# A change to a kernel

A Trainium2 kernel in raw Bass. Each change is traced through the code before it is run; then its result is given, and at the end why.

## The inputs

From the reference program:

~~~python
kernel_name = 'mk_seq_preln_d2_jaxref_r8_10a7f3'
~~~

The reference program's inputs, by name, type and shape:

~~~text
L0_attn_x: float32 [4, 512, 256]
L0_attn_Wq: float32 [256, 256]
L0_attn_Wk: float32 [256, 256]
L0_attn_Wv: float32 [256, 256]
L0_attn_Wo: float32 [256, 256]
L0_ffn_W_up: float32 [1024, 256]
L0_ffn_W_gate: float32 [1024, 256]
L0_ffn_W_down: float32 [256, 1024]
L1_attn_w_qkv: float32 [768, 256]
L1_attn_b_qkv: float32 [768]
L1_attn_w_out: float32 [256, 256]
L1_attn_b_out: float32 [256]
L1_ffn_gate_w: float32 [16, 256]
L1_ffn_gate_b: float32 [16]
L1_ffn_w1_shared: float32 [256, 176]
L1_ffn_w2_shared: float32 [176, 256]
L1_ffn_w3_shared: float32 [256, 176]
L1_ffn_w1_routed: float32 [16, 256, 176]
L1_ffn_w2_routed: float32 [16, 176, 256]
L1_ffn_w3_routed: float32 [16, 256, 176]
~~~

## The kernel

This version passes the check below. Parts that the changes do not touch are left out, as marked.

~~~python
from contextlib import ExitStack
import concourse.bass as bass
from concourse import mybir
ALU = mybir.AluOpType
ACT = mybir.ActivationFunctionType
F32 = mybir.dt.float32
F32R = mybir.dt.float32r
BF16 = mybir.dt.bfloat16
X = mybir.AxisListType.X
P = 128
D = 256
KH = D // P
B, T = 4, 512
TJ = T // P
NTOK = B * T
NH, HD = 16, 16
# ... lines 17 to 20 left out
FM = FF // P
NE, EH = 16, 176
HID = NE * EH
TOP_K = 4
PAIR = 2 * P
NPAIRS = 1 + HID // PAIR
GROUP = 16
NEG = -1.0e30
# ... lines 29 to 37 stand in the diff
ROUTER_PARTS = 7
ROUTER_PAIR = 1
LN0_AGGR = 4
LAG = 2
T_BANK, PO_BANK = 6, 7
LOGIT_BANK = PO_BANK
TURN_AT = ((0, 0), (1, 1), (2, 1), (3, 1))
def attention_order():
    order = []
    for s in range(-1, NP + LAG + 1):
# ... lines 48 to 52 left out
        for u in range(TJ):
            for place in range(3):
                for kind, p, at in turns:
                    if at == (u, place) and (kind == "turn_out" or 0 <= p < NP):
# ... lines 57 to 82 left out
def load_expert_step(sp, wstage, u, slot, w1, w3, w2, done):
    ats = [w1[:, bass.ts(u, PAIR)], w3[:, bass.ts(u, PAIR)], w2[bass.ts(u, PAIR), :]]
    for k in range(3):
        sp.dma_start(wstage[:, slot, k], ats[k].rearrange("(c p) n -> p c n", p=P)).then_inc(done, 16)
def layers(nc, x, wqkv0, wo0, w_up, w_gate, w_down, wqkv1, bqk1, bv1, wo1, bo1, gate_w, gate_b,
           w1, w3, w2, x3_d, routing_d, stage, below, absout, xt4, big, wstage, kept):
    with ExitStack() as ctx:
        def sb(name, shape, dt=F32):
            return ctx.enter_context(nc.sbuf_tensor(name, shape, dt))
        def sem(name):
            return ctx.enter_context(nc.semaphore(name))
        ps = ctx.enter_context(nc.psum_tensor("ps", [P, 8, 512], F32))
        wq0 = sb("wq0", [P, 2, KH, 3 * D], F32R)
        wo0s = sb("wo0s", [P, 2, KH, D], F32R)
        wq1 = sb("wq1", [P, 2, KH, 3 * D], F32R)
        wo1s = sb("wo1s", [P, 2, KH, D], F32R)
        gws = sb("gws", [P, 2, KH, NE], F32R)
        tup = sb("tup", [P, KH, FF], F32R)
        tgate = sb("tgate", [P, KH, FF], F32R)
# ... lines 102 to 110 left out
        bv = sb("bv", [P, 2])
        bo = sb("bo", [P, D])
        gb = sb("gb", [P, NE])
        ident = sb("ident", [P, P])
# ... lines 115 to 122 left out
        xt = sb("xt", [P, 2, KH, T], F32R)
        xt0 = sb("xt0", [P, 2, KH, T], F32R)
# ... lines 125 to 155 left out
        ptr = big[:, 4096:8192].rearrange("p (l m t) -> p l m t", l=2, m=TJ)
        q1 = qv[:, 0:2 * T].rearrange("p (a t) -> p a t", a=2)
        q2 = qv[:, 2 * T:4 * T].rearrange("p (a t) -> p a t", a=2)
        v1 = qv[:, :].rearrange("p (l j n) -> p l j n", l=2, j=TJ)
        gated = pt[:, 0]
        hid = pt[:, 1]
        p1 = pt[:, 0:2].rearrange("p a h t -> p (a h) t")
        def by_tokens(bank):
            return ps[:, bank].rearrange("p (k t) -> p k t", k=KH)
# ... lines 165 to 184 left out
        xt_psum = sem("xt_psum")
        xt_hi = sem("xt_hi")
        xt_lo = sem("xt_lo")
# ... lines 188 to 208 left out
        h_hi = sem("h_hi")
        h_lo = sem("h_lo")
        down_psum = sem("down_psum")
        x2_ready = sem("x2_ready")
        qk1_psum = sem("qk1_psum")
        qk1_hi = sem("qk1_hi")
        qk1_lo = sem("qk1_lo")
# ... lines 216 to 221 stand in the diff
        exp1_done = sem("exp1_done")
        ri1_done = sem("ri1_done")
        p1_ready = sem("p1_ready")
        pt1_psum = sem("pt1_psum")
        pt1_hi = sem("pt1_hi")
        pt1_lo = sem("pt1_lo")
        out1_psum = sem("out1_psum")
# ... lines 229 to 239 left out
        N_ROUTE = 8 + 2 * TJ
# ... lines 241 to 250 left out
        def _(sp):
            def load_weights(n):
                sp.dma_start(staged(n), loads[n].rearrange("(c p) n -> p c n", p=P)).then_inc(
                    w_loaded[n % 2], 16)
            sp.dma_start(xin[:], x[0:T, :].rearrange("(j p) n -> p j n", p=P)).then_inc(x_loaded, 16)
            load_weights(0)
            load_weights(1)
            sp.dma_start(bqk[:], bqk1).then_inc(bias_loaded, 16)
            sp.dma_start(bv[:], bv1).then_inc(bias_loaded, 16)
            sp.dma_start(bo[:], bo1.to_broadcast([P, D])).then_inc(bias_loaded, 16)
            sp.dma_start(gb[:], gate_b.to_broadcast([P, NE])).then_inc(bias_loaded, 16)
            sp.wait_ge(qkv0_split, 2)
            load_weights(2)
            for n in range(3, len(loads)):
                sp.wait_ge(split_end, n - 2)
                load_weights(n)
            def batch(b, more):
                x3_rows = x3_d[bass.ts(b, T), :].rearrange("(j p) n -> p j n", p=P)
                if more:
                    x_rows = x[bass.ts(b + 1, T), :].rearrange("(j p) n -> p j n", p=P)
                    sp.wait_ge(x1_ready, b * TJ + TJ)
                    sp.dma_start(xin[:], x_rows).then_inc(x_loaded, 16)
                sp.wait_ge(x3_ready, b * TJ + TJ)
                sp.dma_start(x3_rows, xres[:]).then_inc(x3_stored, 16)
# ... lines 275 to 281 stand in the diff
            sp.wait_ge(x3_stored, 16 * B)
        @block.gpsimd
        def _(pool):
            def rstd_of(count, k):
                for g in range(2):
                    tiles = slice(2 * g, 2 * g + 2)
                    pool.wait_ge(aggr_done[k], TJ * count - 2 + 2 * g)
                    pool.tensor_tensor(vareps[:, k, tiles], mv[:, k, tiles, 1], epsc[:, tiles], ALU.add)\
# ... lines 290 to 293 left out
            pool.memset(ident[:], 0.0).then_inc(const_zero, 1)
# ... lines 295 to 300 left out
            for m in (ident, identb):
# ... lines 302 to 318 left out
            def prepare_weights():
                parts = {1: wo0s, 2: wq1, 3: wo1s, 4: gws}
                for n, w in parts.items():
# ... lines 322 to 324 left out
                    pool.tensor_tensor(w[:, 1], staged(n), w[:, 0].bitcast(F32), ALU.subtract).then_inc(split_end, 1)
                for k in range(3):
                    pool.wait_ge(abs_summed, k + 1)
                    pool.partition_all_reduce(abstot[:, k:k + 1], abssum[:, k:k + 1], P,
                                              bass.bass_isa.ReduceOp.add).then_inc(scale_step, 1)
                    pool.wait_ge(scale_step, 4 * k + 1)
                    pool.tensor_scalar(tscale[:, k:k + 1], abstot[:, k:k + 1], 1.0 / (FF * D), TEPS,
                                       ALU.mult, ALU.add).then_inc(scale_step, 1)
                    pool.wait_ge(scale_step, 4 * k + 2)
                    pool.tensor_scalar(thalf[:, k:k + 1], tscale[:, k:k + 1], 0.5, 0.0,
                                       ALU.mult, ALU.add).then_inc(scale_step, 1)
                    pool.tensor_scalar(tnhalf[:, k:k + 1], tscale[:, k:k + 1], -0.5, 0.0,
                                       ALU.mult, ALU.add).then_inc(scale_step, 1)
# ... lines 338 to 347 left out
            def rest(b, more):
                rstd_of(b * 3 + 1, 1)
                for m in range(FM):
                    pool.wait_ge(hid_done, b * FM + m + 1)
                    pool.wait_ge(h_hi, b * FM + m + 1)
                    pool.tensor_tensor(hs[:, 1, m], hid[:, m % 2], hs[:, 0, m].bitcast(F32), ALU.subtract)\
                        .then_inc(h_lo, 1)
                    if m == LN0_AGGR and more:
                        rstd_of(b + 2, 0)
                rstd_of(b * 3 + 2, 1)
                pool.wait_ge(xn_ready[1], b * 12 + 2 * TJ)
# ... lines 359 to 365 stand in the diff
            pads()
            prepare_weights()
            pool.wait_ge(bias_loaded, 64)
            with pool.Fori(0, B - 1) as b:
                rest(b, True)
            rest(B - 1, False)
        @block.vector
        def _(dve):
# ... lines 374 to 380 left out
            def normalised(count, k, src):
                for j in range(TJ):
                    if j % 2 == 0:
                        dve.wait_ge(rstd_done[k], 2 * count - 1 + j // 2)
                    dve.tensor_scalar(xn[:, j], src[:, j], mv[:, k, j, 0:1], rstd[:, k, j:j + 1],
                                      ALU.subtract, ALU.mult).then_inc(xn_ready[k], 1)
            def tile_statistics(b, n, j, ready):
                dve.wait_ge(ready, b * TJ + j + 1)
# ... lines 389 to 403 stand in the diff
                dve.tensor_tensor(xt[:, 1, :, at], by_tokens(XT_BANK[t] + g), xt[:, 0, :, at].bitcast(F32),
                                  ALU.subtract).then_inc(xt_lo, 1)
            def low_halves0(b):
                for g in range(2):
                    at = slice(HALF * g, HALF * (g + 1))
                    dve.wait_ge(xt0_hi, b * 2 + g + 1)
                    dve.tensor_tensor(xt0[:, 1, :, at], by_tokens(XT0_BANK + g),
                                      xt0[:, 0, :, at].bitcast(F32), ALU.subtract).then_inc(xt0_lo, 1)
            def low_heads(b, j):
                dve.wait_ge(qk_hi, b * 8 + 2 * j + 2)
                bank = ps[:, 2 * (j % 2)].rearrange("p (h c) -> p h c", h=2 * NH)
                dve.tensor_tensor(qkt[:, j, 0:NH, Q_LO:Q_LO + HD], bank[:, 0:NH],
                                  qkt[:, j, 0:NH, 0:HD].bitcast(F32), ALU.subtract).then_inc(qk_lo, 1)
                dve.tensor_tensor(qkt[:, j, NH:2 * NH, K_LO:K_LO + HD], bank[:, NH:2 * NH],
                                  qkt[:, j, NH:2 * NH, 0:HD].bitcast(F32), ALU.subtract).then_inc(qk_lo, 1)
            def attention(b, first):
                for event in ORDER:
                    kind, p, u = event
                    if kind == "turn_k":
# ... lines 423 to 426 left out
                        if event == NORM3_AT and not first:
                            low_norm3(b - 1)
                    elif kind == "score":
# ... lines 430 to 434 left out
                        if u == TJ - 1:
# ... lines 436 to 439 left out
                            dve.tensor_tensor(qkt[:, :, 2 * p:2 * p + 2, AUX + 1], negm[:, p % 2],
                                              aux.bitcast(F32), ALU.subtract).then_inc(m_ready, 1)
                        if first and (p, u) in TERNARY_AT:
# ... lines 443 to 445 left out
                            dve.scalar_tensor_tensor(w[:, :, :].rearrange("p c n -> p (c n)"), stage[:, (UP + k) % 2],
                                                     thalf[:, k:k + 1], below[:, k % 2], ALU.is_gt, ALU.subtract)\
                                .then_inc(split_end, 1)
                        if not first and p >= ROUTER_PAIR and TJ * (p - ROUTER_PAIR) + u < ROUTER_PARTS:
# ... lines 450 to 460 left out
                    if event == Z_AT:
                        low_half(b, XT_Z, 0)
                low_half(b, XT_Z, 1)
                if not first:
                    dve.wait_ge(x3_stored, b * 16)
                for j in range(TJ):
                    dve.wait_ge(attn_psum, b * TJ + j + 1)
                    dve.tensor_tensor(xres[:, j], ps[:, WO_BANK[j], 0:D], xin[:, j], ALU.add).then_inc(x1_ready, 1)
                    if j:
                        tile_statistics(b, 1, j - 1, x1_ready)
            def feed_forward(b, more):
# ... lines 472 to 486 left out
                for j in range(TJ):
                    dve.wait_ge(down_psum, b * TJ + j + 1)
                    if j == 0:
                        dve.wait_ge(ternary, 1)
                    dve.scalar_tensor_tensor(xres[:, j], ps[:, 4 + j, 0:D], tsgd[:, 0:1], xres[:, j],
                                             ALU.mult, ALU.add).then_inc(x2_ready, 1)
                    if j:
                        tile_statistics(b, 2, j - 1, x2_ready)
            def second_attention(b):
                for m in range(4):
# ... lines 497 to 506 stand in the diff
                    dve.wait_ge(nm1_part, b * TJ + j + 1)
                    dve.tensor_scalar(nm1s[:, j:j + 1], nm1[:, j:j + 1], 1.0 / 16, None, ALU.mult)\
                        .then_inc(nm1_ready, 1)
                def normalise(j):
                    dve.wait_ge(exp1_done, b * TJ + j + 1)
                    dve.reciprocal(ri1[:, j:j + 1], rs1[:, j:j + 1]).then_inc(ri1_done, 1)
                    dve.wait_ge(ri1_done, b * TJ + j + 1)
                    dve.tensor_scalar(p1[:, j], p1[:, j], ri1[:, j:j + 1], None, ALU.mult).then_inc(p1_ready, 1)
                for j in range(TJ):
# ... lines 516 to 528 stand in the diff
                        dve.wait_ge(bias_added, b + 1)
                    dve.tensor_tensor(xres[:, j], ps[:, 4 + j, 0:D], xres[:, j], ALU.add).then_inc(x3_ready, 1)
                    if j:
                        tile_statistics(b, 3, j - 1, x3_ready)
            def low_norm3(b):
                for g in range(2):
                    low_tokens(b, XT_LN3, g)
            def router(b, part):
                at = b * N_ROUTE
                s = score[:, :, 0:NE]
                if part == 0:
                    dve.wait_ge(elog_done, b + 1)
                    dve.tensor_scalar(prob[:], elog[:], 1.0, None, ALU.add).then_inc(route, 1)
                    dve.wait_ge(route, at + 1)
                    dve.reciprocal(elog[:], prob[:]).then_inc(route, 1)
                elif part == 1:
                    dve.wait_ge(route, at + 2)
                    dve.tensor_tensor(s, elog[:], gb[:].rearrange("p (a e) -> p a e", a=1).to_broadcast(
                        [P, TJ, NE]), ALU.add).then_inc(route, 1)
                elif part == 2:
                    dve.wait_ge(route, at + 3)
# ... lines 550 to 552 left out
                elif part == 3:
                    dve.wait_ge(route, at + 3 + TJ)
                    dve.tensor_reduce(topsum[:], top8[:, :, 0:TOP_K], X, ALU.add).then_inc(route, 1)
                    dve.tensor_copy(top4[:, :, 0:TOP_K], top8[:, :, 0:TOP_K]).then_inc(route, 1)
                elif part == 4:
                    dve.wait_ge(route, at + 5 + TJ)
# ... lines 559 to 561 left out
                elif part == 5:
                    dve.wait_ge(route, at + 6 + 2 * TJ)
                    dve.tensor_tensor(prob[:], others[:, :, 0:NE], s, ALU.not_equal).then_inc(route, 1)
                    dve.wait_ge(route, at + 7 + 2 * TJ)
                    dve.tensor_tensor(prob[:], prob[:], s, ALU.mult).then_inc(route, 1)
                else:
                    dve.wait_ge(route, at + 8 + 2 * TJ)
                    dve.tensor_tensor(probs[:], prob[:], topinv[:].rearrange(
                        "p (j a) -> p j a", a=1).to_broadcast([P, TJ, NE]), ALU.mult).then_inc(probs_ready, 1)
            def rest(b, more):
                tile_statistics(b, 1, TJ - 1, x1_ready)
                normalised(b * 3 + 1, 1, xres)
                for g in range(2):
                    low_tokens(b, XT_LN1, g)
# ... lines 576 to 580 left out
                for g in range(2):
                    low_tokens(b, XT_LN2, g)
# ... lines 583 to 599 left out
            dve.tensor_tensor(wq0[:, 1], staged(0), wq0[:, 0].bitcast(F32), ALU.subtract).then_inc(qkv0_split, 1)
            low_halves0(0)
            for j in range(TJ):
                low_heads(0, j)
            attention(0, True)
            dve.wait_ge(bias_loaded, 64)
            with dve.Fori(0, B - 1) as b:
                rest(b, True)
                attention(b + 1, False)
            rest(B - 1, False)
            for part in range(ROUTER_PARTS):
# ... lines 611 to 623 stand in the diff
                act.activation(xt[:, 0, :, at], by_tokens(XT_BANK[t] + g), ACT.Copy).then_inc(xt_hi, 1)
            def high_halves0(b):
                for g in range(2):
                    at = slice(HALF * g, HALF * (g + 1))
                    act.wait_ge(xt0_psum, b * 2 + g + 1)
                    act.activation(xt0[:, 0, :, at], by_tokens(XT0_BANK + g), ACT.Copy).then_inc(xt0_hi, 1)
            def high_heads(b):
                for j in range(TJ):
                    act.wait_ge(qkv_psum, b * TJ + j + 1)
                    bank = ps[:, 2 * (j % 2)].rearrange("p (h a c) -> p h a c", h=2 * NH, a=1)
                    act.activation(qkt[:, j, 0:NH, 0:AUX].rearrange("p h (a c) -> p h a c", c=HD)[:, :, 0:3:2],
                                   bank[:, 0:NH].to_broadcast([P, NH, 2, HD]), ACT.Copy).then_inc(qk_hi, 1)
                    act.activation(qkt[:, j, NH:2 * NH, 0:AUX].rearrange("p h (a c) -> p h a c", c=HD)[:, :, 0:2],
                                   bank[:, NH:2 * NH].to_broadcast([P, NH, 2, HD]), ACT.Copy).then_inc(qk_hi, 1)
                    act.activation(vh[:, j, :, 0:HD], ps[:, 2 * (j % 2) + 1, 0:D].rearrange("p (h c) -> p h c", h=NH),
                                   ACT.Copy).then_inc(v_ready, 1)
            def keep_routing(b):
                rows = routing_d[:, bass.ts(b, T)].rearrange("(e g) n -> e g n", e=NE)
                act.wait_ge(probt_psum, b + 1)
                act.activation(probt[:], ps[0:NE, T_BANK], ACT.Copy).then_inc(probt_ready, 1)
# ... lines 644 to 646 left out
            def attention(b, first):
                for event in ORDER:
                    kind, p, u = event
                    if kind in ("turn_k", "turn_q", "turn_shifted_q"):
# ... lines 651 to 664 left out
                        act.activation(to, ps[0:rows, T_BANK], ACT.Copy).then_inc(turn_read, 1)
                        if event == NORM3_AT and not first:
# ... lines 667 to 676 left out
                    elif kind == "copy_out":
# ... lines 678 to 680 left out
                        act.activation(ot[:, p % 2], ps[:, PO_BANK], ACT.Copy).then_inc(out_copied, 1)
                    if first and event in ABS_AT:
# ... lines 683 to 686 left out
                    if event == LOGITS_AT and not first:
                        keep_norm3(b - 1)
                    if event == Z_AT:
                        if not first:
                            act.wait_ge(kept, b * 32 - 16)
                        high_half(b, XT_Z, 0)
                high_half(b, XT_Z, 1)
                if not first:
                    keep_routing(b - 1)
            def feed_forward(b):
                def high(m):
                    act.wait_ge(hid_done, b * FM + m + 1)
                    act.activation(hs[:, 0, m], hid[:, m % 2], ACT.Copy).then_inc(h_hi, 1)
# ... lines 700 to 702 left out
                    if m >= 2:
                        act.wait_ge(hid_done, b * FM + m - 1)
                    act.activation(gated[:, r], ps[:, 2 * r], ACT.Silu, scale=tscale[:, 0:1]).then_inc(silu_done, 1)
                    if m:
                        high(m - 1)
                high(FM - 1)
            def second_attention(b):
# ... lines 710 to 727 stand in the diff
                feed_forward(b)
                if more:
                    high_halves0(b + 1)
                for g in range(2):
                    high_tokens(b, XT_LN2, g)
                second_attention(b)
                if more:
# ... lines 735 to 738 left out
            def high_norm3(b):
                for g in range(2):
                    high_tokens(b, XT_LN3, g)
            def keep_norm3(b):
                act.wait_ge(xt_lo, b * 2 * NXT + 2 * NXT)
                act.dma_start(xt4[:, bass.ts(b, 2 * KH)].bitcast(F32), xt[:].rearrange("p l k t -> p (l k) t").bitcast(F32))\
# ... lines 745 to 749 left out
            act.activation(wq0[:, 0], staged(0), ACT.Copy).then_inc(qkv0_split, 1)
# ... lines 751 to 754 left out
            with act.Fori(0, B - 1) as b:
                rest(b, True)
                attention(b + 1, False)
            rest(B - 1, False)
            act.wait_ge(kept, 32 * B - 16)
            keep_routing(B - 1)
        @block.tensor
        def _(pe):
            def turn_half(bank, kh, src):
                for j in range(TJ):
                    mm = pe.transpose(ps[:, bank + kh, P * j:P * (j + 1)], src[:, j, P * kh:P * (kh + 1)], ident[:])
                mm.then_inc(xt_psum, 1)
            def turn_norm(bank, done, ready, count):
                for j in range(TJ):
                    pe.wait_ge(ready, count + j + 1)
                    for kh in range(KH):
                        mm = pe.transpose(by_tokens(bank + j // 2)[:, kh, P * (j % 2):P * (j % 2 + 1)],
                                          xn[:, j, P * kh:P * (kh + 1)], ident[:])
                    if j % 2:
                        mm.then_inc(done, 1)
            def halves_ready(b, t):
                for kh in range(KH):
                    pe.wait_ge(xt_lo, b * 2 * NXT + 2 * t + kh + 1)
            def product(out, left, right, start=True, stop=True):
                terms = [(l, r, kh) for kh in range(KH) for l, r in ((0, 0), (1, 0), (0, 1))]
                for n, (l, r, kh) in enumerate(terms):
                    mm = pe.matmul(out, left(l, kh), right(r, kh), start=start and n == 0,
                                   stop=stop and n == len(terms) - 1)
                return mm
            def x_tile(j):
                return lambda part, kh: xt[:, part, kh, P * j:P * (j + 1)]
            def turn_norm0(b):
                turn_norm(XT0_BANK, xt0_psum, xn_ready[0], b * TJ)
            def project(b):
                for kh in range(KH):
# ... lines 790 to 800 left out
            def turn_probs(b):
                pe.wait_ge(probs_ready, b + 1)
                for j in range(TJ):
                    mm = pe.transpose(ps[0:NE, T_BANK, P * j:P * (j + 1)], probs[:, j], ident[:])
                mm.then_inc(probt_psum, 1)
            def turn_norm3(b):
                turn_norm(XT_BANK[XT_LN3], xt_psum, xn_ready[1], b * 12 + 2 * TJ)
            def attention(b, first):
                pe.wait_ge(qk_lo, b * 8 + 8)
                pe.wait_ge(pads_ready, b * 3 + 3)
                for event in ORDER:
                    kind, p, u = event
                    if kind.startswith("turn"):
# ... lines 814 to 820 left out
                        for j in range(TJ):
# ... lines 822 to 826 left out
                            mm = pe.transpose(ps[:, T_BANK, P * j:P * (j + 1)], src, ident[:])
                        mm.then_inc(turned, 1)
                    elif kind in ("score", "scoreT"):
# ... lines 830 to 839 left out
                        for h, keys in enumerate((ka, kb)):
                            if kind == "score":
# ... lines 842 to 844 left out
                                mm = pe.matmul(ps[:, 2 * s + h, d:d + P], identb[:], mask_q[:],
                                               start=False, stop=True)
                            else:
# ... lines 848 to 850 left out
                                mm = pe.matmul(ps[:, 2 * s + h, 0:P], identb[:], mask_k[:],
                                               start=False, stop=True)
                        mm.then_inc(scored if kind == "score" else scored_t, 1)
                    elif kind == "value":
# ... lines 855 to 857 left out
                        if n == 0 and not first:
# ... lines 859 to 861 left out
                        for h in range(2):
                            at = 32 * (2 * (p % 2) + h)
                            mm = pe.matmul(ps[at:at + 32, PO_BANK, P * u:T], vh[:, u, 2 * p + h],
                                           pt[:, n % 3, h, 0:w], start=u == 0, stop=u == TJ - 1)
                        mm.then_inc(pv_done, 1)
                    if not first and event == NORM3_AT:
                        turn_norm3(b - 1)
                    if not first and event == LOGITS_AT:
                        logits(b - 1)
                    if event == Z_AT:
                        pe.wait_ge(turn_read, b * N_TURN_READS + turn_reads(("turn_out", 1, 0)))
                        turn_half(XT_BANK[XT_Z], 0, xn)
                pe.wait_ge(turn_read, b * N_TURN_READS + N_TURN_READS)
                turn_half(XT_BANK[XT_Z], 1, xn)
                if not first:
                    turn_probs(b - 1)
                pe.wait_ge(split_end, 1)
                for kh in range(KH):
                    pe.wait_ge(xt_lo, b * 2 * NXT + 2 * XT_Z + kh + 1)
                    for j in range(TJ):
                        for l, r in ((0, 0), (1, 0), (0, 1)):
                            mm = pe.matmul(ps[:, WO_BANK[j], 0:D], x_tile(j)(l, kh), wo0s[:, r, kh],
                                           start=kh == 0 and l == 0 and r == 0, stop=kh == 1 and r == 1)
                        if kh == 1:
                            mm.then_inc(attn_psum, 1)
                if not first:
                    pe.wait_ge(probt_ready, b)
            def feed_forward(b):
                halves_ready(b, XT_LN1)
                pe.wait_ge(split_end, 7)
                def down(m):
                    pe.wait_ge(h_lo, b * FM + m + 1)
                    for j in range(TJ):
                        for part in range(2):
                            mm = pe.matmul(ps[:, 4 + j, 0:D], hs[:, part, m, P * j:P * (j + 1)], tdown[:, m],
                                           start=m == 0 and part == 0, stop=m == FM - 1 and part == 1)
                        if m == FM - 1:
                            mm.then_inc(down_psum, 1)
                for m in range(FM + 2):
                    if m < FM:
# ... lines 902 to 904 left out
                        for w, bank in ((tup, 2 * r), (tgate, 2 * r + 1)):
                            for kh in range(KH):
                                for part in range(2):
                                    mm = pe.matmul(ps[:, bank], w[:, kh, P * m:P * (m + 1)], xt[:, part, kh],
                                                   start=kh == 0 and part == 0, stop=kh == 1 and part == 1)
                            mm.then_inc(up_psum, 1)
                    if m >= 2:
                        down(m - 2)
            def second_attention(b, more):
                halves_ready(b, XT_LN2)
                pe.wait_ge(split_end, 2)
                for m in range(4):
                    if more and m == XT0_BANK:
# ... lines 918 to 947 stand in the diff
                pe.wait_ge(split_end, 4)
                for j in range(TJ):
                    mm = product(ps[:, LOGIT_BANK, NE * j:NE * (j + 1)], x_tile(j), lambda part, kh: gws[:, part, kh])
                mm.then_inc(logits_psum, 1)
            def rest(b, more):
                turn_norm(XT_BANK[XT_LN1], xt_psum, xn_ready[1], b * 12 + 0)
                feed_forward(b)
                if more:
                    turn_norm0(b + 1)
                turn_norm(XT_BANK[XT_LN2], xt_psum, xn_ready[1], b * 12 + 4)
# ... lines 958 to 969 left out
            with pe.Fori(0, B - 1) as b:
                rest(b, True)
                attention(b + 1, False)
            rest(B - 1, False)
            turn_probs(B - 1)
def experts(nc, w1, w3, w2, x3_d, routing_d, xt4, wstage, kept, out):
    with ExitStack() as ctx:
        def sb(name, shape, dt=F32):
            return ctx.enter_context(nc.sbuf_tensor(name, shape, dt))
        def sem(name):
            return ctx.enter_context(nc.semaphore(name))
        ps = ctx.enter_context(nc.psum_tensor("eps", [P, 8, 512], F32))
        routing = sb("routing", [P, 2, 2, NTOK])
        x3 = sb("x3", [P, NTOK // P, D])
        acc = sb("acc", [P, KH, NTOK])
        ident = sb("eident", [P, P])
        w13s = sb("w13s", [P, 2, 2, 2, KH, PAIR], F32R)
        w2s = sb("w2s", [P, 2, 2, 2, D], F32R)
# ... lines 988 to 991 left out
        ys = sb("ys", [P, 4, 2, T], F32R)
# ... lines 993 to 1004 left out
        y_hi = sem("y_hi")
        y_lo = sem("y_lo")
        y_used = sem("y_used")
        half_psum = sem("half_psum")
        acc_zeroed = sem("acc_zeroed")
        acc_done = sem("acc_done")
        acc_turned = sem("acc_turned")
# ... lines 1012 to 1017 stand in the diff
            step(0, 0)
            with eng.Fori(0, LOOPS) as k:
                step(2 * k + 1, 1)
                step(2 * k + 2, 0)
            step(NPAIRS - 1, 1)
        @block.sync
        def _(sp):
            def load_routing(u, slot):
                for s in range(2):
                    at = (2 * u + s - 2) * (P // GROUP)
                    rows = routing_d[bass.ds(at, P // GROUP), :].rearrange("(g a) n -> g a n", a=1)
                    sp.dma_start(routing[:, slot, s], rows.to_broadcast([P // GROUP, GROUP, NTOK]))\
                        .then_inc(routing_loaded[slot], 16)
            def load(u, slot):
                sp.wait_ge(y_ready, NU * (u - 1))
                load_expert_step(sp, wstage, u, slot, w1, w3, w2, w_loaded[slot])
                load_routing(u, slot)
            sp.wait_ge(kept, 32 * B)
            load_routing(1, 1)
            sp.dma_start(x3[:], x3_d.rearrange("(j p) n -> p j n", p=P)).then_inc(x3_loaded, 16)
            with sp.Fori(1, LOOPS + 1) as k:
                load(2 * k, 0)
                load(2 * k + 1, 1)
            for c in range(B):
                sp.wait_ge(summed, c + 1)
                sp.dma_start(out[bass.ts(c, T), :].rearrange("(j p) n -> p j n", p=P),
                             x3[:, TJ * c:TJ * (c + 1)]).then_inc(stored, 16)
            sp.wait_ge(stored, 16 * B)
        @block.gpsimd
        def _(pool):
            pool.memset(ident[:], 0.0).then_inc(zeroed, 1)
            pool.wait_ge(zeroed, 1)
            pool.affine_select(out=ident[:], in_=ident[:], compare_op=ALU.not_equal, fill=1.0, base=0,
                               pattern=[[-1, P]], channel_multiplier=1).then_inc(ident_ready, 1)
            def split_low(u, slot):
                pool.wait_ge(w_hi, 2 * u + 2)
                pool.tensor_tensor(w13s[:, slot, 1], wstage[:, slot, 0:2], w13s[:, slot, 0].bitcast(F32),
                                   ALU.subtract).then_inc(w_lo, 1)
                pool.tensor_tensor(w2s[:, slot, 1], wstage[:, slot, 2], w2s[:, slot, 0].bitcast(F32), ALU.subtract)\
                    .then_inc(w_lo, 1)
            def step(u, slot):
                for n in range(NU):
                    pool.wait_ge(y_hi, NU * u + n + 1)
                    pool.tensor_tensor(ys[:, n % 4, 1], y[:, n % 2], ys[:, n % 4, 0].bitcast(F32), ALU.subtract)\
                        .then_inc(y_lo, 1)
                    if n == 3 and not (isinstance(u, int) and u == NPAIRS - 1):
                        split_low(u + 1, 1 - slot)
# ... lines 1065 to 1067 left out
        def _(act):
            def split(slot, round_):
                if round_ is not None:
                    act.wait_ge(w_loaded[slot], 48 * round_)
                act.activation(w13s[:, slot, 0], wstage[:, slot, 0:2], ACT.Copy).then_inc(w_hi, 1)
                act.activation(w2s[:, slot, 0], wstage[:, slot, 2], ACT.Copy).then_inc(w_hi, 1)
            def step(u, slot, next_round, shared=False, last=False):
                for n in range(NU):
                    r = n % 2
                    act.wait_ge(up_psum, NU * u + n + 1)
                    if shared:
# ... lines 1079 to 1081 left out
                    else:
                        act.activation(h1[:, r], ps[:, 3 * r], ACT.Copy).then_inc(h1_copied, 1)
# ... lines 1084 to 1086 left out
                    if not (shared and n < 4):
                        act.wait_ge(y_used, NU * u + n - 3)
                    act.activation(ys[:, n % 4, 0], y[:, r], ACT.Copy).then_inc(y_hi, 1)
                    if n == 3 and not last:
                        if not shared:
                            act.wait_ge(y_used, NU * u)
                        split(1 - slot, next_round)
            split(0, None)
            step(0, 0, None, shared=True)
            with act.Fori(0, LOOPS) as k:
                step(2 * k + 1, 1, k + 1)
                step(2 * k + 2, 0, k + 1)
            step(NPAIRS - 1, 1, None, last=True)
        @block.vector
# ... lines 1101 to 1110 stand in the diff
                for n in range(NU):
                    r = n % 2
                    dve.wait_ge(h1_copied, NU * u + n + 1)
                    if shared:
                        if n >= 2:
                            dve.wait_ge(y_lo, n - 1)
                        dve.tensor_tensor(y[:, r], ps[:, 3 * r + 1], h1[:, r], ALU.mult).then_inc(y_ready, 1)
                    else:
                        dve.tensor_tensor(gate[:, r], ps[:, 3 * r + 1], h1[:, r], ALU.mult).then_inc(gate_done, 1)
                        if n == 0:
                            dve.wait_ge(routing_loaded[slot], 32 * routed_round)
                        dve.wait_ge(y_lo, NU * u + n - 1)
                        dve.wait_ge(silu_done, NU * (u - 1) + n + 1)
                        tokens = bass.ts(n // 2, T)
                        dve.tensor_tensor(y[:, r], routing[:, slot, n % 2, tokens], act_h[:, r], ALU.mult)\
                            .then_inc(y_ready, 1)
                    if n % 2 and not (shared and n == 1):
                        c = n // 2 - 1
                        if c < 0:
                            accumulate(B * u - 1, B - 1)
                        else:
                            accumulate(B * u + c, c)
            dve.memset(acc[:], 0.0).then_inc(acc_zeroed, 1)
            dve.wait_ge(acc_zeroed, 1)
            step(0, 0, None)
            with dve.Fori(0, LOOPS) as k:
                step(2 * k + 1, 1, k + 1)
                step(2 * k + 2, 0, k + 1)
            step(NPAIRS - 1, 1, LOOPS + 1)
            accumulate(B * NPAIRS - 1, B - 1)
            dve.wait_ge(x3_loaded, 16)
# ... lines 1142 to 1148 stand in the diff
        def _(pe):
            def up(u, slot, n):
                r, c, s = n % 2, n // 2, n % 2
                shared = isinstance(u, int) and u == 0
                if not (shared and n < 2):
                    pe.wait_ge(y_ready, NU * u + n - 1)
                if n == 0:
                    pe.wait_ge(w_hi, 2 * u + 2)
                    pe.wait_ge(w_lo, 2 * u + 2)
                for k in range(2):
                    terms = [(l, q, kh) for kh in range(KH) for l, q in ((0, 0), (1, 0), (0, 1))]
                    for i, (l, q, kh) in enumerate(terms):
                        mm = pe.matmul(ps[:, 3 * r + k], w13s[:, slot, l, k, kh, P * s:P * (s + 1)],
                                       xt4[:, 2 * KH * c + KH * q + kh], start=i == 0, stop=i == len(terms) - 1)
                mm.then_inc(up_psum, 1)
# ... lines 1164 to 1175 stand in the diff
                mm.then_inc(y_used, 1)
            def step(u, slot):
                shared = isinstance(u, int) and u == 0
                for n in range(NU):
                    up(u, slot, n)
                    if n >= 2:
                        down(u, slot, n - 2)
                    elif not shared:
                        down(u - 1, 1 - slot, NU - 2 + n)
# ... lines 1185 to 1187 left out
            pe.wait_ge(ident_ready, 1)
            for c in range(B):
                pe.wait_ge(acc_done, 2 * (B * (NPAIRS - 1) + c + 1))
                if c == 0:
                    pe.wait_ge(y_ready, NU * NPAIRS)
                if c >= 2:
                    pe.wait_ge(summed, c - 1)
                for j in range(TJ):
# ... lines 1196 to 1202 stand in the diff
    x3_d = nc.dram_tensor("x3_kept", [NTOK, D], F32).ap()
    routing_d = nc.dram_tensor("routing_kept", [HID // GROUP, NTOK], F32).ap()
    with ExitStack() as ctx:
        with nc.sbuf_tensor("stage", [P, 2, 2048], F32) as stage, nc.sbuf_tensor("below", [P, 2, 2048], BF16) as below, \
                nc.sbuf_tensor("absout", [P, 2048], BF16) as absout:
            pass
        xt4 = ctx.enter_context(nc.sbuf_tensor("xt4", [P, B * 2 * KH, T], F32R))
        with nc.sbuf_tensor("wstage", [P, 2, 3, 2, PAIR], F32) as wstage:
            pass
        big = ctx.enter_context(nc.sbuf_tensor("big", [P, 8192], F32R))
# ... lines 1213 to 1217 left out
def kernel(**inputs):
# ... lines 1219 to 1222 left out
    def padded(shared, axis):
        fill = [(0, 0), (0, 0)]
        fill[axis] = (0, PAIR - EH)
        return np.pad(shared, fill)
# ... lines 1227 to 1253 left out
    return r.results[0]["out"].reshape(B, T, D)
~~~

## The check

Each version is built for the chip and then run in the instruction-level simulator with its race detector on. The run must end, and the outputs must be finite and agree with the reference within bounds. A version can fail by a data race, a semaphore race, a deadlock, NaN or inf, wrong values, a read of memory that it has not written, or a refusal by the build. The simulator fills memory that was never written with NaN and refuses most reads of bytes that still belong to an earlier tile. The race detector takes semaphore waits and drains, with what follows from them, as order. Queue order serves between TensorE's matmuls and transposes, except in the row-tile case below; on another engine it does not order a compute instruction's write after an earlier compute instruction's read, whatever the distance. It also counts as data races, when nothing orders them, two engines on one PSUM bank and 32-partition quadrant, reads included; two matmuls from different row tiles of one tiling mode into one bank and quadrant; and two Pool instructions in which different Q7 cores both read or both write the same 16 partitions, the cores being counted from each operand's start partition. A wait on an engine's compute instruction covers its earlier compute instructions. Most reads of SBUF or PSUM bytes last written under another tensor's name are refused, padding included.

## Change 1, to the kernel above

~~~diff
--- before.py
+++ after.py
@@ -29,9 +29,9 @@
 EPS = 1e-5
 TEPS = 1e-8
 LOGIT_PAD = 20
-XT_Z, XT_LN1, XT_LN2, XT_CTX, XT_LN3 = range(5)
-NXT = 5
-XT_BANK = {XT_Z: 2, XT_LN1: 0, XT_LN2: 0, XT_CTX: 0, XT_LN3: 4}
+XT_Z, XT_LN1, XT_LN2, XT_LN3 = range(4)
+NXT = 4
+XT_BANK = {XT_Z: 2, XT_LN1: 0, XT_LN2: 0, XT_LN3: 4}
 XT0_BANK = 2
 WO_BANK = (4, 5, 0, 1)
 HALF = T // 2
@@ -216,6 +216,9 @@
         v1_psum = sem("v1_psum")
         v1_hi = sem("v1_hi")
         v1_lo = sem("v1_lo")
+        ctx_psum = sem("ctx_psum")
+        ctx_hi = sem("ctx_hi")
+        ctx_lo = sem("ctx_lo")
         s1_psum = sem("s1_psum")
         nm1_part = sem("nm1_part")
         nm1_ready = sem("nm1_ready")
@@ -275,7 +278,7 @@
             with sp.Fori(0, B - 1) as b:
                 batch(b, True)
             batch(B - 1, False)
-            sp.wait_ge(xt_psum, (B - 1) * 2 * NXT + 2 * XT_CTX + 2)
+            sp.wait_ge(ctx_psum, 2 * B)
             load_expert_step(sp, wstage, 0, 0, w1, w3, w2, first_loaded)
             load_expert_step(sp, wstage, 1, 1, w1, w3, w2, first_loaded)
             sp.wait_ge(first_loaded, 96)
@@ -359,7 +362,7 @@
                 pool.tensor_tensor(xres[:], xres[:], bo[:].rearrange("p (a n) -> p a n", a=1).to_broadcast([P, TJ, D]),
                                    ALU.add).then_inc(bias_added, 1)
                 if more:
-                    pool.wait_ge(xt_psum, b * 2 * NXT + 2 * XT_CTX + 2)
+                    pool.wait_ge(ctx_psum, b * 2 + 2)
                     pool.tensor_tensor(pfence[:], epsc[:, 0:1], epsc[:, 0:1], ALU.add)
                     pads()
                 rstd_of(b * 3 + 3, 1)
@@ -389,15 +392,10 @@
                 statistics(1, j, xres)
                 if j % 2:
                     aggregate(b * 3 + n, 1, (j - 1, j))
-            def low_half(b, t, kh, bias=None):
-                bank = ps[:, XT_BANK[t] + kh]
+            def low_half(b, t, kh):
                 dve.wait_ge(xt_hi, b * 2 * NXT + 2 * t + kh + 1)
-                if bias is None:
-                    dve.tensor_tensor(xt[:, 1, kh], bank, xt[:, 0, kh].bitcast(F32), ALU.subtract)\
-                        .then_inc(xt_lo, 1)
-                else:
-                    dve.scalar_tensor_tensor(xt[:, 1, kh], bank, bias, xt[:, 0, kh].bitcast(F32),
-                                             ALU.add, ALU.subtract).then_inc(xt_lo, 1)
+                dve.tensor_tensor(xt[:, 1, kh], ps[:, XT_BANK[t] + kh], xt[:, 0, kh].bitcast(F32), ALU.subtract)\
+                    .then_inc(xt_lo, 1)
             def low_tokens(b, t, g):
                 at = slice(HALF * g, HALF * (g + 1))
                 dve.wait_ge(xt_hi, b * 2 * NXT + 2 * t + g + 1)
@@ -497,10 +495,12 @@
                     dve.wait_ge(qk1_hi, b * 4 + m + 1)
                     dve.scalar_tensor_tensor(qk1[:, 1, m], ps[:, m], bqk[:, m:m + 1], qk1[:, 0, m].bitcast(F32),
                                              ALU.add, ALU.subtract).then_inc(qk1_lo, 1)
-                for j in range(TJ):
+                def low_values(j):
                     dve.wait_ge(v1_hi, b * TJ + j + 1)
                     dve.tensor_tensor(v1[:, 1, j], ps[:, 4 + j, 0:D], v1[:, 0, j].bitcast(F32), ALU.subtract)\
                         .then_inc(v1_lo, 1)
+                low_values(0)
+                low_values(1)
                 def maximum(j):
                     dve.wait_ge(s1_psum, b * TJ + j + 1)
                     dve.tensor_reduce(nm1[:, j:j + 1], ps[:, j], X, ALU.max, negate=True).then_inc(nm1_part, 1)
@@ -516,13 +516,21 @@
                     maximum(j)
                     if j:
                         normalise(j - 1)
+                low_values(2)
                 normalise(TJ - 1)
-                for i in range(TJ):
-                    dve.wait_ge(pt1_hi, b * TJ + i + 1)
-                    dve.tensor_tensor(ptr[:, 1, i], ps[:, 4 + i], ptr[:, 0, i].bitcast(F32), ALU.subtract)\
-                        .then_inc(pt1_lo, 1)
-                for kh in range(KH):
-                    low_half(b, XT_CTX, kh, bv[:, kh:kh + 1])
+                low_values(3)
+                for g in range(2):
+                    for c in range(2):
+                        dve.wait_ge(pt1_hi, b * 4 + 2 * g + c + 1)
+                        at = (slice(None), slice(2 * c, 2 * c + 2), slice(HALF * g, HALF * (g + 1)))
+                        dve.tensor_tensor(ptr[:, 1][at], by_tokens(4 + 2 * g + c), ptr[:, 0][at].bitcast(F32),
+                                          ALU.subtract).then_inc(pt1_lo, 1)
+                for g in range(2):
+                    dve.wait_ge(ctx_hi, b * 4 + 2 * g + 2)
+                    for kh in range(KH):
+                        dve.scalar_tensor_tensor(xt[:, 1, kh, HALF * g:HALF * (g + 1)], by_tokens(g)[:, kh],
+                                                 bv[:, kh:kh + 1], xt[:, 0, kh, HALF * g:HALF * (g + 1)].bitcast(F32),
+                                                 ALU.add, ALU.subtract).then_inc(ctx_lo, 1)
                 for j in range(TJ):
                     dve.wait_ge(out1_psum, b * TJ + j + 1)
                     if j == 0:
@@ -611,13 +619,9 @@
                 router(B - 1, part)
         @block.scalar
         def _(act):
-            def high_half(b, t, kh, bias=None):
-                bank = ps[:, XT_BANK[t] + kh]
+            def high_half(b, t, kh):
                 act.wait_ge(xt_psum, b * 2 * NXT + 2 * t + kh + 1)
-                if bias is None:
-                    act.activation(xt[:, 0, kh], bank, ACT.Copy).then_inc(xt_hi, 1)
-                else:
-                    act.activation(xt[:, 0, kh], bank, ACT.Identity, bias=bias).then_inc(xt_hi, 1)
+                act.activation(xt[:, 0, kh], ps[:, XT_BANK[t] + kh], ACT.Copy).then_inc(xt_hi, 1)
             def high_tokens(b, t, g):
                 at = slice(HALF * g, HALF * (g + 1))
                 act.wait_ge(xt_psum, b * 2 * NXT + 2 * t + g + 1)
@@ -710,18 +714,27 @@
                 for m in range(4):
                     act.wait_ge(qk1_psum, b * 4 + m + 1)
                     act.activation(qk1[:, 0, m], ps[:, m], ACT.Identity, bias=bqk[:, m:m + 1]).then_inc(qk1_hi, 1)
-                for j in range(TJ):
+                def high_values(j):
                     act.wait_ge(v1_psum, b * TJ + j + 1)
                     act.activation(v1[:, 0, j], ps[:, 4 + j, 0:D], ACT.Copy).then_inc(v1_hi, 1)
-                for j in range(TJ):
+                high_values(0)
+                high_values(1)
+                for j in range(TJ):
+                    if j >= 2:
+                        high_values(j)
                     act.wait_ge(nm1_ready, b * TJ + j + 1)
                     act.activation(p1[:, j], ps[:, j], ACT.Exp, bias=nm1s[:, j:j + 1], scale=1.0 / 16,
                                    accum_out=rs1[:, j:j + 1]).then_inc(exp1_done, 1)
-                act.wait_ge(pt1_psum, b * TJ + TJ)
-                for i in range(TJ):
-                    act.activation(ptr[:, 0, i], ps[:, 4 + i], ACT.Copy).then_inc(pt1_hi, 1)
-                for kh in range(KH):
-                    high_half(b, XT_CTX, kh, bv[:, kh:kh + 1])
+                for g in range(2):
+                    act.wait_ge(pt1_psum, b * TJ + 2 * g + 2)
+                    for c in range(2):
+                        act.activation(ptr[:, 0, 2 * c:2 * c + 2, HALF * g:HALF * (g + 1)], by_tokens(4 + 2 * g + c),
+                                       ACT.Copy).then_inc(pt1_hi, 1)
+                for g in range(2):
+                    act.wait_ge(ctx_psum, b * 2 + g + 1)
+                    for kh in range(KH):
+                        act.activation(xt[:, 0, kh, HALF * g:HALF * (g + 1)], by_tokens(g)[:, kh], ACT.Identity,
+                                       bias=bv[:, kh:kh + 1]).then_inc(ctx_hi, 1)
             def rest(b, more):
                 for g in range(2):
                     high_tokens(b, XT_LN1, g)
@@ -918,30 +931,39 @@
                         pe.wait_ge(xt0_lo, b * 2 + 4)
                     product(ps[:, m], lambda part, kh: wq1[:, part, kh, P * m:P * (m + 1)],
                             lambda part, kh: xt[:, part, kh]).then_inc(qk1_psum, 1)
-                for j in range(TJ):
+                def values(j):
                     product(ps[:, 4 + j, 0:D], x_tile(j), lambda part, kh: wq1[:, part, kh, 2 * D:3 * D])\
                         .then_inc(v1_psum, 1)
+                values(0)
+                values(1)
                 pe.wait_ge(qk1_lo, b * 4 + 4)
                 for j in range(TJ):
                     product(ps[:, j], lambda part, kh: qk1[:, part, kh, P * j:P * (j + 1)],
                             lambda part, kh: qk1[:, part, 2 + kh]).then_inc(s1_psum, 1)
-                pe.wait_ge(v1_lo, b * TJ + TJ)
-                for j in range(TJ):
+                values(2)
+                values(3)
+                for j in range(TJ):
+                    if j % 2 == 0:
+                        pe.wait_ge(v1_lo, b * TJ + j + 2)
                     pe.wait_ge(p1_ready, b * TJ + j + 1)
                     for i in range(TJ):
-                        mm = pe.transpose(ps[:, 4 + i, P * j:P * (j + 1)], p1[:, j, P * i:P * (i + 1)], ident[:])
+                        mm = pe.transpose(by_tokens(4 + 2 * (j // 2) + i // 2)[:, i % 2, P * (j % 2):P * (j % 2 + 1)],
+                                          p1[:, j, P * i:P * (i + 1)], ident[:])
                     mm.then_inc(pt1_psum, 1)
-                for hh in range(KH):
-                    for i in range(TJ):
-                        if hh == 0:
-                            pe.wait_ge(pt1_lo, b * TJ + i + 1)
-                        for l, r in ((0, 0), (1, 0), (0, 1)):
-                            mm = pe.matmul(ps[:, hh], v1[:, l, i, P * hh:P * (hh + 1)], ptr[:, r, i],
-                                           start=i == 0 and l == 0 and r == 0, stop=i == TJ - 1 and r == 1)
-                    mm.then_inc(xt_psum, 1)
-                halves_ready(b, XT_CTX)
+                for g in range(2):
+                    pe.wait_ge(pt1_lo, b * TJ + 2 * g + 2)
+                    for hh in range(KH):
+                        at = slice(HALF * g, HALF * (g + 1))
+                        for i in range(TJ):
+                            for l, r in ((0, 0), (1, 0), (0, 1)):
+                                mm = pe.matmul(by_tokens(g)[:, hh], v1[:, l, i, P * hh:P * (hh + 1)], ptr[:, r, i, at],
+                                               start=i == 0 and l == 0 and r == 0, stop=i == TJ - 1 and r == 1)
+                        if hh == KH - 1:
+                            mm.then_inc(ctx_psum, 1)
                 pe.wait_ge(split_end, 3)
                 for j in range(TJ):
+                    if j % 2 == 0:
+                        pe.wait_ge(ctx_lo, b * 4 + j + 2)
                     product(ps[:, 4 + j, 0:D], x_tile(j), lambda part, kh: wo1s[:, part, kh]).then_inc(out1_psum, 1)
             def logits(b):
                 halves_ready(b, XT_LN3)
@@ -1012,6 +1034,7 @@
         summed = sem("summed")
         stored = sem("stored")
         block = ctx.enter_context(nc.Block())
+        SUM_BANKS = ((6, 7), (2, 5))
         NU = 2 * B
         LOOPS = (NPAIRS - 2) // 2
         def steps(eng, step):
@@ -1101,10 +1124,10 @@
         def _(dve):
             def accumulate(c, chunk):
                 dve.wait_ge(half_psum, c + 1)
-                dve.tensor_tensor(acc[:, 0, bass.ts(chunk, T)], ps[:, 6], acc[:, 0, bass.ts(chunk, T)], ALU.add)\
+                dve.tensor_tensor(acc[:, 0, bass.ts(chunk, T)], ps[:, SUM_BANKS[chunk % 2][0]], acc[:, 0, bass.ts(chunk, T)], ALU.add)\
                     .then_inc(acc_done, 1)
                 dve.wait_ge(y_used, 2 * c + 2)
-                dve.tensor_tensor(acc[:, 1, bass.ts(chunk, T)], ps[:, 7], acc[:, 1, bass.ts(chunk, T)], ALU.add)\
+                dve.tensor_tensor(acc[:, 1, bass.ts(chunk, T)], ps[:, SUM_BANKS[chunk % 2][1]], acc[:, 1, bass.ts(chunk, T)], ALU.add)\
                     .then_inc(acc_done, 1)
             def step(u, slot, routed_round):
                 shared = isinstance(u, int) and u == 0
@@ -1142,7 +1165,7 @@
             for c in range(B):
                 dve.wait_ge(acc_turned, c + 1)
                 rows = x3[:, TJ * c:TJ * (c + 1)]
-                at = 4 * (c % 2)
+                at = 3 * (c % 2)
                 dve.tensor_tensor(rows, ps[:, at:at + 2].rearrange("p a (j n) -> p (a j) n", j=2), rows, ALU.add)\
                     .then_inc(summed, 1)
         @block.tensor
@@ -1164,12 +1187,12 @@
             def down(u, slot, n):
                 c, s = n // 2, n % 2
                 shared = isinstance(u, int) and u == 0
-                if s == 0 and not (shared and n == 0):
-                    pe.wait_ge(acc_done, 2 * (B * u + c))
+                if s == 0 and not (shared and c < 2):
+                    pe.wait_ge(acc_done, 2 * (B * u + c - 1))
                 pe.wait_ge(y_lo, NU * u + n + 1)
                 for half in range(KH):
                     for l, q in ((0, 0), (1, 0), (0, 1)):
-                        mm = pe.matmul(ps[:, 6 + half], w2s[:, slot, l, s, P * half:P * (half + 1)], ys[:, n % 4, q],
+                        mm = pe.matmul(ps[:, SUM_BANKS[c % 2][half]], w2s[:, slot, l, s, P * half:P * (half + 1)], ys[:, n % 4, q],
                                        start=s == 0 and l == 0 and q == 0, stop=s == 1 and q == 1)
                     if s == 1 and half == 0:
                         mm.then_inc(half_psum, 1)
@@ -1196,7 +1219,7 @@
                     for half in range(KH):
                         at = D * (j % 2) + P * half
                         first = T * c + P * j
-                        mm = pe.transpose(ps[:, 4 * (c % 2) + j // 2, at:at + P], acc[:, half, first:first + P],
+                        mm = pe.transpose(ps[:, 3 * (c % 2) + j // 2, at:at + P], acc[:, half, first:first + P],
                                           ident[:])
                 mm.then_inc(acc_turned, 1)
 def program(nc, t, out):
~~~

### Trace

1. Hunks in order.
- Constants: XT_CTX is dropped, NXT goes 5→4, and XT_LN3 becomes index 3 with bank 4.
- Semaphores: ctx_psum, ctx_hi and ctx_lo are added.
- SP: the wait before the wstage loads becomes ctx_psum >= 2B.
- Pool: the wait before pads() becomes ctx_psum >= 2b+2.
- DVE: low_half loses its bias form. low_values are interleaved with the softmax. The ptr lows go by query half g and key pair c. Context lows go into xt[:,1] by half.
- ACT: the same reshaping on the high side.
- PE: values(2) and values(3) move behind the scores. Transposes go to banks 4+2g+i//2, context to banks 0 and 1 by half, and out1 waits ctx_lo per half.
- Experts: SUM_BANKS is ((6,7),(2,5)). DVE accumulate and PE down use it. The acc_done wait is one chunk looser. Final transposes use banks 0,1 and 3,4.

2. xt counters. Per batch the increments are Z 2, LN1 2, LN2 2, LN3 2, which is 8 = 2*NXT. LN3 waits `b*2*NXT + 2*t + g + 1`, i.e. 8b+7 and 8b+8, and keep_norm3 waits xt_lo 8b+8. The three context semaphores each have one incrementing engine: PE 2, ACT 4 and DVE 4 per batch, matching the multipliers b*2, b*4 and b*4. Any hidden use of XT_CTX cannot be seen. Printed uses are all replaced.

3. The moved values. Could values(2) and values(3) hit live banks or a changed xt? They write banks 6 and 7. The last users were down's output, read by DVE before x2_ready, and those lead through the LN2 statistics to halves_ready(b, XT_LN2). xt is next written by ACT after ctx_psum, which PE signals on a later instruction. Ordered.

4. Circular waits in the softmax.
- PE: qk1 ×4, values 0,1, scores 0–3 after qk1_lo 4, values 2,3, then transposes.
- ACT: hv0, hv1, exp0, exp1, hv2, exp2, hv3, exp3.
- DVE: lv0, lv1, max0, max1, norm0, max2, norm1, max3, norm2, lv2, norm3, lv3.
- norm2 needs exp2, which needs hv2, which needs v1_psum 3; PE gets there with no further wait on DVE after qk1_lo. exp3 needs nm1_ready 4, produced by max3 before norm2. lv3 needs hv3, already ahead of exp3. Transposes j=0 need v1_lo 2, and j=2 needs v1_lo 4. The order is acyclic.

5. Transposes against the banks. j=0,1 write banks 4,5, whose v1 data was read by ACT then DVE; `pe.wait_ge(v1_lo, b * TJ + j + 2)` with j=0 gives 2, covering both. j=2,3 write 6,7 under count 4. ACT reads banks 4,5 after pt1_psum 4b+2 while PE may be in 6,7: distinct banks, so no collision. DVE's read of bank 4+2g+c follows pt1_hi 4b+2g+c+1, the ACT read of that same bank; ACT is by then at most on another bank.

6. Layout. Query block j and key block i land in bank 4+2(j//2)+i//2, columns 256(i%2)+128(j%2). Reading bank 4+2g+c as [P,2,256] into `ptr[:, 0, 2 * c:2 * c + 2, HALF * g:...]` gives i = 2c+(i%2) and t = 256g+128(j%2). For j=3, i=2: bank 7, columns 128..255, ptr block 2, tokens 384..511. Correct. DVE's `ptr[:, 1][at]` has shape [P,2,256], equal to its operands.

7. Context matmuls. g=0 waits pt1_lo 4b+2, which covers c=0 and c=1, so all four key blocks for tokens 0..255 are present. Bank 0 last held scores for j=0, read by DVE max and ACT exp; PE has waited p1_ready for all j. Does hh=1's start flag harm hh=0 in the same bank? The Trainium skill's PSUM page says a first_mm matmul clears the written bits over the bank, not the data; hh=0's group has closed with stop, so its sums stay.

8. Evacuation. ACT reads bank g after ctx_psum 2b+g+1. DVE waits ctx_hi 4b+2g+2, after both kh copies of that bank, so the two engines never share it. PE's g=1 writes bank 1 while ACT reads bank 0. A wait of 2g+kh+1 would have overlapped; the printed value does not. The bias is bv[:,kh:kh+1] on [P,256], legal on both engines, with one PSUM tensor input on DVE.

9. out1. j=0 needs ctx_lo 4b+2, both kh of tokens 0..255; j=2 needs 4b+4. It writes banks 4..7, whose ptr data was read before pt1_lo 4b+4, already waited for by context g=1. Later PE use of banks 0,1 follows ctx_lo 4b+4. x3 then uses banks 4+j as before.

10. Overlay users. pads() and the wstage loads overwrite parts of big. ctx_psum 2b+2 arrives on the last context matmul, after every ptr and qk1 read by PE; DVE's ptr reads reach it through pt1_lo. For the last batch 2B=8 equals 2*3+2. qv's next writers on ACT and DVE come after ctx_psum or ctx_hi, so v1 reads are done.

11. Experts. up uses 3r+k: banks 0,1,3,4; banks 2,5,6,7 are free for sums. With q=4u+c, parity of c equals parity of q as B=4. down(q) reuses q−2's banks and needs 2(q−1) increments: `2 * (B * u + c - 1)`. q=0,1 are exempt, q=2 waits 2, q=4 waits 6, and the last, c=3, waits 2(4u+2). accumulate(B*u−1, B−1) reads (2,5), which c=3 wrote.

12. Does the looser wait lose ordering for DVE's in-place acc? accumulate(q) rereads what q−4 wrote. half_psum q+1 follows PE's acc_done 2(q−1), covering accumulates through q−2. q=4 is covered by 6 increments, and q<4 by acc_zeroed. ys reuse rests on y_used, the up banks on y_ready, and weight slots on y_used; none rests on acc_done. A looser wait cannot add a deadlock.

13. Inside accumulate, bank 6 is read after half_psum while PE may write bank 7; the second read waits y_used 2q+2. PE's next chunk is in 2 and 5. No shared bank.

14. Final sums. Chunk 0 transposes into 0,1 and chunk 1 into 3,4, while DVE may still accumulate from 2,5,6,7. The old bank 5 would clash; 3*(c%2) avoids it. y_ready NU*NPAIRS closes the earlier reads of 0,1,3,4. c=2 waits summed 1. DVE's `at = 3 * (c % 2)` matches PE. The hidden lines 1185–1187 between are taken as unchanged.

15. Resources: three more semaphores, no new buffer. The printed and omitted declarations in layers sit below the 256 on the core, of which some are reserved.

16. Weighing: no fault was found. The riskiest new access is PE refilling a sum pair while DVE still accumulates from that pair; `pe.wait_ge(acc_done, 2 * (B * u + c - 1))` closes it. Next is the shared context bank between ACT and DVE, closed by `ctx_hi, b * 4 + 2 * g + 2`. The forecast is that the version passes.

Verdict before the run: it passes the check (chance of passing: 92 in 100).

### Result

The version passed the check.

## Why change 1 passed

A near version failed with a data race:

~~~text
PsumBankConflict: PSUM bank conflict (core 0): DVE READ(ps) and the earlier Activation READ(ps) both use PSUM bank 0, partitions 0-31, and nothing orders them: the earlier instruction is Activation instruction #120 and engine DVE is only synchronized with Activation instructions through #119.
Prior Instruction I-1817 : ACT Activation out=[dt.float32r@xt_set+512:[[2048, 128], [1, 256]]] in=[dt.float32@ps_set+256:[[4096, 128], [1, 256]], dt.float32@bv_set+1:[[2, 128], [1, 1]], 1, 0] func=ActivationFunctionType.Identity  update:S[ctx_hi]++1
[cut]
~~~

From that version to this one:

~~~diff
--- before.py
+++ after.py
@@ -527,6 +527,6 @@
                                           ALU.subtract).then_inc(pt1_lo, 1)
                 for g in range(2):
+                    dve.wait_ge(ctx_hi, b * 4 + 2 * g + 2)
                     for kh in range(KH):
-                        dve.wait_ge(ctx_hi, b * 4 + 2 * g + kh + 1)
                         dve.scalar_tensor_tensor(xt[:, 1, kh, HALF * g:HALF * (g + 1)], by_tokens(g)[:, kh],
                                                  bv[:, kh:kh + 1], xt[:, 0, kh, HALF * g:HALF * (g + 1)].bitcast(F32),
@@ -1166,5 +1166,5 @@
                 dve.wait_ge(acc_turned, c + 1)
                 rows = x3[:, TJ * c:TJ * (c + 1)]
-                at = 4 * (c % 2)
+                at = 3 * (c % 2)
                 dve.tensor_tensor(rows, ps[:, at:at + 2].rearrange("p a (j n) -> p (a j) n", j=2), rows, ALU.add)\
                     .then_inc(summed, 1)
@@ -1220,5 +1220,5 @@
                         at = D * (j % 2) + P * half
                         first = T * c + P * j
-                        mm = pe.transpose(ps[:, 4 * (c % 2) + j // 2, at:at + P], acc[:, half, first:first + P],
+                        mm = pe.transpose(ps[:, 3 * (c % 2) + j // 2, at:at + P], acc[:, half, first:first + P],
                                           ident[:])
                 mm.then_inc(acc_turned, 1)
~~~

The place where it could most easily have broken is the context evacuation. One bank now holds both `kh` halves of a token half: `by_tokens(g)[:, kh]`. ACT makes two copies from bank `g`, each incrementing `ctx_hi`, and DVE reads the same bank. `dve.wait_ge(ctx_hi, b * 4 + 2 * g + 2)`, placed before the `kh` loop, holds DVE until both copies are done.

The near version waited `b * 4 + 2 * g + kh + 1` inside the loop. For g=0, kh=0 that is 4b+1, so only the first copy was covered. The message fits: the ACT instruction reads `ps_set+256` with `bv_set+1` and writes `xt_set+512`, which is kh=1 in bank 0, and DVE is synchronized only through #119. The DVE instruction is cut; it is likely the kh=0 low half. The columns are disjoint, but the check and the Trainium skill's PSUM page both count by bank and quadrant, reads included. Before the change each `kh` had its own bank, so a wait of kh+1 was enough.

The near version's `4 * (c % 2)` likely held a second clash: bank 5 also carries the odd chunks' sums. The message does not name it (not run separately). `3 * (c % 2)` keeps the transposes in banks 0, 1, 3 and 4.

On a chip. No chip run of this version is shown, and a pass in the simulator leaves that open.

The trace in hindsight. The forecast was right. Step 8 decided it: it stated that 2g+kh+1 would have overlapped and that the printed 2g+2 does not, which is the near version's failure. Step 14 found the bank 5 clash, which the passing version does not have: chunk 1 needs only `acc_done` through chunk 1, while chunk 3's sum may still be in bank 5. Step 10 leaned on left-out layout of `big` and `qv`, step 14 on the left-out lines 1185 to 1187 between PE's `step` and the final transposes, and step 15 guessed the semaphore total from partly printed declarations. The pass settles those three for the build and the simulator.

To carry over. When data that had a PSUM bank per half is repacked so that two halves share one bank, check that the second engine's wait covers all of the first engine's reads of that bank, not only those of its own columns.
